# A change to a kernel

A Trainium2 kernel in raw Bass. Each change is traced through the code before it is run; then its result is given, and at the end why.

## The inputs

From the reference program:

~~~python
kernel_name = 'mk_flamingo_gated_d2_seqx_r8_d25e2c'
~~~

The reference program's inputs, by name, type and shape:

~~~text
x: float32 [8, 128, 256]
ctx_2048: float32 [8, 128, 256]
g_xattn: float32 [2]
g_ffn: float32 [2]
L0_xattn_ssm_kernel: float32 [16, 256]
L0_xattn_D: float32 [16]
L0_ffn_w_gate: float32 [256, 64]
L0_ffn_w_shared_up: float32 [256, 128]
L0_ffn_w_shared_down: float32 [64, 256]
L0_ffn_w_up: float32 [64, 256, 64]
L0_ffn_w_down: float32 [64, 32, 256]
L1_xattn_time_decay: float32 [256]
L1_xattn_time_first: float32 [256]
L1_ffn_gate_weight: float32 [8, 256]
L1_ffn_w_gate: float32 [8, 176, 256]
L1_ffn_w_up: float32 [8, 176, 256]
L1_ffn_w_down: float32 [8, 256, 176]
L1_ffn_w_shared_gate: float32 [352, 256]
L1_ffn_w_shared_up: float32 [352, 256]
L1_ffn_w_shared_down: float32 [256, 352]
~~~

## The kernel

This version passes the check below. Parts that the changes do not touch are left out, as marked.

~~~python
from contextlib import ExitStack
import concourse.bass as bass
from concourse import mybir
F32 = mybir.dt.float32
F32R = mybir.dt.float32r
BF16 = mybir.dt.bfloat16
U32 = mybir.dt.uint32
I32 = mybir.dt.int32
ALU = mybir.AluOpType
ACT = mybir.ActivationFunctionType
AX = mybir.AxisListType
P = 128
B, R, C = 8, 128, 256
NT = C // P
HEADS, HD = 16, 8
HG = 4
NHG = HEADS // HG
KW = HD * HD
BLK = NT * HG
LN_EPS = 1e-5
KT = 3
CP = KT * P
# ... lines 23 to 32 left out
WD1 = [ES1 * min(CF1, H1 - a) for a in range(0, H1, CF1)]
CH1 = len(WD1)
UW1 = 2 * sum(WD1)
NK1 = sum(-(-w // P) for w in WD1)
Q1 = CH0 * B
L0 = 4
W0 = NT * UW0 + NK0 * C
NP0 = 16
PC0 = W0 // NP0
NPZ, NPL = 1, 5
GR1 = 4
NU1 = GR1 * B
PCU1 = NT * UW1 // NU1
ND1 = NK1
DPR = 3 * KT
D1_OVER = -(-DPR * C // (2 * CP))
DP0 = ND1 - KT - 1
DOWNS0 = [list(range(a, b)) for a, b in ((0, 0), (0, 0), (0, 2), (2, 4), (4, 7), (7, DP0))]
Z0_POOL = (0, 1, 2, 3)
LAG = 3
Q_END = Q1 + CH1 * B
DOWNS1 = [list(range(DP0 + a, DP0 + b)) for a, b in ((0, 2), (2, 2), (2, 3), (3, ND1 - DP0), (0, 0))]
PIECES0 = (1, 2, 4, 5)
SPLITS0 = (0, 1, 3, 4)
RT0, RT1 = 11, 11
WK = 10
PK = 2
Y0 = 4
S_GATE, S_TD, S_FS = 0, 4, 4 + NT
S_WG0 = S_FS + NT
S_WG1 = S_WG0 + NT * E0
SMALL = S_WG1 + NT * E1
def build(nc, small_d, x, ctx_t, ctx_rev, conv_pad, w0, w1, taps_d, out):
    es = ExitStack()
    with es:
        def sb(name, shape, dt=F32, stack=es):
            return stack.enter_context(nc.sbuf_tensor(name, shape, dt))
        def pb(name, shape):
            return es.enter_context(nc.psum_tensor(name, shape, F32))
        def sem(name):
            return es.enter_context(nc.semaphore(name))
        small = sb("small", [P, SMALL])
        gates_sb = small[:, S_GATE:S_GATE + 4]
        td = small[:, S_TD:S_TD + NT]
        fs = small[:, S_FS:S_FS + NT]
        wg0 = small[:, S_WG0:S_WG1].rearrange("p (t e) -> p t e", t=NT)
        wg1 = small[:, S_WG1:SMALL].rearrange("p (t e) -> p t e", t=NT)
# ... lines 80 to 85 left out
        ident = sb("ident", [P, P])
        tri = sb("tri", [P, P], BF16)
        ones = sb("ones", [P, P], BF16)
        iota0 = sb("iota0", [P, E0])
        nhalf = sb("nhalf", [P, B])
        gt = sb("gt", [P, 4])
        tdc = sb("tdc", [P, NT])
        etd = sb("etd", [P, NT])
        dc = sb("dc", [P, NT])
        umax = sb("umax", [P, NT])
        umin = sb("umin", [P, NT])
        c1 = sb("c1", [P, NT])
        c2 = sb("c2", [P, NT])
        bst = sb("bst", [P, 6])
        mv = sb("mv", [P, 2])
        ve = sb("ve", [P, 1])
        rs = sb("rs", [P, 1])
        xn = sb("xn", [P, C])
        a_stage = ExitStack()
        padded = sb("padded", [HEADS, 3 * P + 1], stack=a_stage)
        bstq = sb("bstq", [P, B, 6], stack=a_stage)
        mvq = sb("mvq", [P, B, 2], stack=a_stage)
# ... lines 108 to 122 left out
        w1u_lo = sb("w1u_lo", [P, NT * UW1], F32R)
        ct = sb("ct", [P, NT, B, R])
        sil = sb("sil", [P, CP])
        av = sb("av", [P, CP])
        hw = sb("hw", [P, 2, CP])
        hT_hi = sb("hT_hi", [P, 2, CP], F32R)
        hT_lo = sb("hT_lo", [P, 2, CP], F32R)
        ek = sb("ek", [P, NT, R])
        ev = sb("ev", [P, NT, R])
        sa = sb("sa", [P, NT, R + 1])
        sb_ = sb("sb_", [P, NT, R + 1])
        xn2 = sb("xn2", [P, C])
        yt = xn2[:, :].rearrange("p (t r) -> p t r", t=NT)
        eq = sb("eq", [P, TOP0, E0])
        xT = sb("xT", [P, NT, R])
        xT_hi = sb("xT_hi", [P, 2, NT, R], F32R)
        xT_lo = sb("xT_lo", [P, 2, NT, R], F32R)
        es0 = sb("es0", [P, E0])
        sc = sb("sc", [P, E0])
# ... lines 142 to 156 left out
        U = [pb(f"U{i}", [P, 2, 512]) for i in range(2)]
        HT = [pb(f"HT{i}", [P, 512]) for i in range(2)]
        DN = pb("DN", [P, 512])
        M0 = pb("M0", [P, 512])
        Y = [U[0][:, 0, :], U[0][:, 1, :], U[1][:, 0, :], U[1][:, 1, :]]
        M = [M0, HT[0], HT[1], DN] + Y
        TURN, LG, PS = M0[:, 0:C], M0[:, C:C + E0], M0[:, C + E0:C + 2 * E0]
        g1 = g[:, :, E0 - E1:E0 - E1 + ES1]
        LG1 = M0[:, C:C + E1]
        def up0(low, t, a, b):
            return (w0_hi, w0_lo)[low][:, t * UW0 + a:t * UW0 + b]
        def up1(low, t, a, b):
            return (w1u_hi, w1u_lo)[low][:, t * UW1 + a:t * UW1 + b]
        def down0(low, k):
            return (w0_hi, w0_lo)[low][:, NT * UW0 + k * C:NT * UW0 + (k + 1) * C]
        def down1_at(k):
            return (k // DPR) * UW0 + (k % DPR) * C
        def down1(low, k):
            return (w0_hi, w0_lo)[low][:, down1_at(k):down1_at(k) + C]
        ctx_in = [sem(f"ctx_in{i}") for i in range(NT)]
        x_in, small_in, ct_in, out_done = sem("x_in"), sem("small_in"), sem("ct_in"), sem("out_done")
        toep0_in, toep_in = sem("toep0_in"), sem("toep_in")
        w0_in = [sem(f"w0_in{i}") for i in range(L0)]
        w1_in = [sem(f"w1_in{i}") for i in range(L0)]
        down1_in = [sem(f"down1_in{j}") for j in range(CH1)]
        pad_in, with_d, taps_out = sem("pad_in"), sem("with_d"), sem("taps_out")
        memset_ok, const_ok, iota_ok = sem("memset_ok"), sem("const_ok"), sem("iota_ok")
        passed_dve, passed_pool = sem("passed_dve"), sem("passed_pool")
        setup_dve, setup_act = sem("setup_dve"), sem("setup_act")
        s0_hi, s0_lo = sem("s0_hi"), sem("s0_lo")
        s1_hi, s1_lo = sem("s1_hi"), sem("s1_lo")
        qstep, qvar_ok, qrstd_ok, qn_ok = sem("qstep"), sem("qvar_ok"), sem("qrstd_ok"), sem("qn_ok")
        qT_ps, qT_ok = sem("qT_ps"), sem("qT_ok")
        z_dve, z_pool, z0_pool = sem("z_dve"), sem("z_pool"), sem("z0_pool")
        conv_ps, oc_ok = sem("conv_ps"), sem("oc_ok")
        prod_ok = sem("prod_ok")
        oT_ps, x1_ok = sem("oT_ps"), sem("x1_ok")
        ln_step, var_ok, rstd_ok, xn_ok = sem("ln_step"), sem("var_ok"), sem("rstd_ok"), sem("xn_ok")
        xT_ps, xT_ok, xT_hi_ok, xT_lo_ok = sem("xT_ps"), sem("xT_ok"), sem("xT_hi_ok"), sem("xT_lo_ok")
        lg_ps, nmx_ok, exp_ok, route, mask_ok = sem("lg_ps"), sem("nmx_ok"), sem("exp_ok"), sem("route"), sem("mask_ok")
        pos_ps, g_ok, run_ok = sem("pos_ps"), sem("g_ok"), sem("run_ok")
        up_ps, sil_ok, av_ok, hw_ok = sem("up_ps"), sem("sil_ok"), sem("av_ok"), sem("hw_ok")
        hT_ps, hT_hi_ok, hT_lo_ok, down_ps = sem("hT_ps"), sem("hT_hi_ok"), sem("hT_lo_ok"), sem("down_ps")
        x2_ok, x4_ok, pad_ok, hpad_ok = sem("x2_ok"), sem("x4_ok"), sem("pad_ok"), sem("hpad_ok")
        ln2_step, var2_ok, rstd2_ok, xn2_ok = sem("ln2_step"), sem("var2_ok"), sem("rstd2_ok"), sem("xn2_ok")
        kT_ps, ek_ok, ev_ok, wk, pk = sem("kT_ps"), sem("ek_ok"), sem("ev_ok"), sem("wk"), sem("pk")
        y_ok, yT_ps, x3_ok = sem("y_ok"), sem("yT_ps"), sem("x3_ok")
        block = es.enter_context(nc.Block())
        def tiles(width):
            return -(-width // P)
        def width0(j, last=False):
            return WD0[j] if j < CH0 else (WD1 if last else WD0)[j - CH0]
        def width1(j):
            return WD1[j % CH1]
        def pieces0(columns):
            return -(-columns // PC0)
        def z_dve_count(hg, h):
            own = [i for i in range(HG) if i not in Z0_POOL]
            return HG + len(own) * (hg - 1) + own.index(h) + 1 if hg else h + 1
        def dyn(t, b):
            if isinstance(b, int):
                return t[:, b]
            return t[:, bass.ds(b, 1)].rearrange("p o c -> p (o c)")
        def ctx_of(b):
            if isinstance(b, int):
                return ct[:, :, b, :]
            return ct[:, :, bass.ds(b, 1), :].rearrange("p t o r -> p t (o r)")
        @block.sync
        def _(sp):
            def toeplitz(hg, signal):
                src = bass.AP(taps_d.tensor, hg * (HG * 3 * P), [[1, P], [3 * P, HG], [1, 2 * P]])
                sp.dma_start(tz[:, hg % 2], src).then_inc(signal, 16)
# ... lines 229 to 261 left out
        def _(pool):
# ... lines 263 to 273 left out
            def z_of(t, hg, h, signal):
                rows = cr[:, t, :, bass.ds(hg * (HG * HD) + h * HD, HD)]
                pool.tensor_tensor(z[:, t, h, :].rearrange("p (b i j) -> p b i j", b=B, i=HD),
                                   rows.unsqueeze(3).to_broadcast([P, B, HD, HD]),
                                   rows.unsqueeze(2).to_broadcast([P, B, HD, HD]), ALU.mult).then_inc(signal, 1)
            def low0(m):
                pool.wait_ge(s0_hi, m + 1)
                at = bass.ds(m * PC0, PC0)
                pool.tensor_tensor(w0_lo[:, at], w0_raw[:, at], w0_hi[:, at].bitcast(F32),
                                   ALU.subtract).then_inc(s0_lo, 1)
# ... lines 284 to 290 left out
            with pool.Fori(0, NHG - 1) as hg:
                for h in range(HG):
                    pool.wait_ge(conv_ps, BLK * hg + NT * (h + 1))
                    z_of(1, hg + 1, h, z_pool)
                    if h in Z0_POOL:
                        z_of(0, hg + 1, h, z0_pool)
                    if h < NPZ:
                        low0(NPZ * hg + h)
            for m in range(NPZ * (NHG - 1), NP0 - NPL):
                low0(m)
            def rstd(n):
                pool.wait_ge(var_ok, n + 1)
                pool.tensor_tensor(rs[:], ve[:], nhalf[:, 0:1], ALU.pow).then_inc(rstd_ok, 1)
            def rstd2(b):
                pool.wait_ge(var2_ok, b + 1)
                pool.tensor_tensor(rs2[:], ve2[:], nhalf[:, 0:1], ALU.pow).then_inc(rstd2_ok, 1)
            def xT_low(n, par):
                pool.wait_ge(xT_hi_ok, n + 1)
                pool.tensor_tensor(xT_lo[:, par], xT[:], xT_hi[:, par].bitcast(F32), ALU.subtract)\
                    .then_inc(xT_lo_ok, 1)
            def weigh(q, par, weights, experts, width):
                pool.wait_ge(av_ok, q + 1)
                if not (isinstance(q, int) and q < 2):
                    pool.wait_ge(hT_ps, q - 1)
                pool.tensor_tensor(hw[:, par, 0:width].rearrange("p (e h) -> p e h", e=experts),
                                   av[:, 0:width].rearrange("p (e h) -> p e h", e=experts),
                                   weights.unsqueeze(2).to_broadcast([P, experts, width // experts]), ALU.mult)\
                    .then_inc(hw_ok, 1)
            def weigh0(q, c, par):
                experts = WD0[c] // H0
                weigh(q, c % 2, g[:, par, c * CE0:c * CE0 + experts], experts, WD0[c])
            def weigh1(q, c, par):
                weigh(q, (CH1 * par + c) % 2, g1[:, par, :], ES1, WD1[c])
            def low_up1(m):
                pool.wait_ge(s1_hi, m + 1)
                at = bass.ds(m * PCU1, PCU1)
                pool.tensor_tensor(w1u_lo[:, at], w1_raw[:, at], w1u_hi[:, at].bitcast(F32),
                                   ALU.subtract).then_inc(s1_lo, 1)
            def own_terms(b):
                pool.wait_ge(ct_in, 16)
                pool.wait_ge(ek_ok, b + 1)
                pool.tensor_tensor(ev[:], ek[:], ctx_of(b), ALU.mult).then_inc(ev_ok, 1)
            def scaled_sum(b, s, count):
                pool.wait_ge(wk, WK * b + count)
                pool.tensor_tensor(s[:, :, 0:R], s[:, :, 0:R], c1[:].unsqueeze(2).to_broadcast([P, NT, R]),
                                   ALU.mult).then_inc(pk, 1)
            def divided(b):
                pool.wait_ge(kT_ps, b + 1)
                pool.sem_inc(passed_pool, 1)
                pool.tensor_copy(yt[:, :, 0:1], ctx_of(b)[:, :, 0:1]).then_inc(y_ok, 1)
                pool.wait_ge(wk, WK * b + WK)
                pool.tensor_tensor(yt[:, :, 1:R], ev[:, :, 1:R], ek[:, :, 1:R], ALU.mult).then_inc(y_ok, 1)
            def low_down1(k):
                pool.wait_ge(s1_hi, NU1 + k + 1)
                at = down1_at(k)
                pool.tensor_tensor(w0_lo[:, at:at + C], w0_raw[:, at:at + C], w0_hi[:, at:at + C].bitcast(F32),
                                   ALU.subtract).then_inc(s1_lo, 1)
            def step0(b, par, first, last):
                q = CH0 * b + LAG
                for k in range(CH0):
                    c, tile_par = (k + LAG) % CH0, par if k < CH0 - LAG else 1 - par
                    if k == 0:
                        if not first:
                            rstd2(b - 1)
                        rstd(b + 1)
                    if k == 1:
                        xT_low(b + 1, 1 - par)
                    if k == 3 and not first:
                        scaled_sum(b - 1, sb_, 2)
                    if k == CH0 - LAG:
                        pool.wait_ge(g_ok, b + 2)
                    if k == 5 and not first:
                        divided(b - 1)
                    (weigh1 if last and c < LAG else weigh0)(q + k, c, tile_par)
                    if k == 2 and not first:
                        own_terms(b - 1)
                    if k == 3 and not first:
                        scaled_sum(b - 1, sa, 4)
                    if last:
                        for m in DOWNS0[k]:
                            low_down1(m)
                    elif first and k > 1:
                        for m in (2 * k - 4, 2 * k - 3):
                            low_up1(m)
                    elif not first and k in PIECES0:
                        low_up1(GR1 * b + (GR1 + PIECES0.index(k)))
            rstd(0)
            low0(NP0 - NPL)
            xT_low(0, 0)
            for m in range(NP0 - NPL + 1, NP0):
                low0(m)
            pool.wait_ge(g_ok, 1)
            for c in range(LAG):
                weigh0(c, c, 0)
            step0(0, 0, True, False)
            with pool.Fori(0, (B - 2) // 2) as i:
                for k in range(2):
                    step0(2 * i + (k + 1), 1 - k, False, False)
            step0(B - 1, 1, False, True)
            def step1(b, par, first, last):
                q = CH1 * b + (Q1 + LAG)
                for k in range(CH1 if not last else CH1 - LAG):
                    if k == 0:
                        if first:
                            rstd2(B - 1)
                        if not last:
                            rstd(b + (B + 1))
                    if k == 1 and not last:
                        xT_low(b + (B + 1), 1 - par)
                    if k == 2 and first:
                        scaled_sum(B - 1, sb_, 2)
                        scaled_sum(B - 1, sa, 4)
                    if k == CH1 - LAG:
                        pool.wait_ge(g_ok, b + (B + 2))
                    if k == 4 and first:
                        divided(B - 1)
                    weigh1(q + k, (k + LAG) % CH1, par if k < CH1 - LAG else 1 - par)
                    if k == 1 and first:
                        own_terms(B - 1)
                    if first:
                        for m in DOWNS1[k]:
                            low_down1(m)
            step1(0, 0, True, False)
            with pool.Fori(0, (B - 2) // 2) as i:
                for k in range(2):
                    step1(2 * i + (k + 1), 1 - k, False, False)
            step1(B - 1, 1, False, True)
        @block.scalar
        def _(act):
            act.wait_ge(small_in, 16)
            act.activation(gt[:], gates_sb, ACT.Tanh).then_inc(setup_act, 1)
            act.wait_ge(setup_dve, 4)
            act.activation(etd[:], tdc[:], ACT.Exp).then_inc(setup_act, 1)
            act.wait_ge(setup_act, 2)
            act.activation(dc[:], etd[:], ACT.Exp, scale=-1.0).then_inc(setup_act, 1)
            act.activation(c1[:], umax[:], ACT.Exp, scale=-1.0).then_inc(setup_act, 1)
            act.activation(c2[:], umin[:], ACT.Exp).then_inc(setup_act, 1)
            for b in range(B):
                act.wait_ge(qT_ps, b + 1)
                act.activation(qt[:, :, b, :], M[b % 4][:, 0:C].rearrange("p (t r) -> p t r", t=NT),
                               ACT.Copy).then_inc(qT_ok, 1)
            for i in range(L0):
                act.wait_ge(w0_in[i], 16)
                for m in range(i * NP0 // L0, (i + 1) * NP0 // L0):
                    at = slice(m * PC0, (m + 1) * PC0)
                    act.activation(w0_hi[:, at], w0_raw[:, at], ACT.Copy).then_inc(s0_hi, 1)
            def turned(n, par):
                act.wait_ge(xT_ps, n + 1)
                act.activation(xT[:].rearrange("p t r -> p (t r)"), TURN, ACT.Copy).then_inc(xT_ok, 1)
                act.activation(xT_hi[:, par].rearrange("p t r -> p (t r)"), TURN, ACT.Copy).then_inc(xT_hi_ok, 1)
            def exp0(b):
                act.wait_ge(lg_ps, b + 1)
                act.activation(es0[:], LG, ACT.Exp, scale=-1.0).then_inc(exp_ok, 1)
            def exp1(b):
                act.wait_ge(nmx_ok, b + 1)
                act.activation(es0[:, 0:E1], LG1, ACT.Exp, bias=nmx[:, 0:1]).then_inc(exp_ok, 1)
            def ek_of(b):
                act.wait_ge(kT_ps, b + 1)
                act.activation(ek[:].rearrange("p t r -> p (t r)"), TURN, ACT.Exp).then_inc(ek_ok, 1)
            def silu(q, par, width):
                act.wait_ge(up_ps, q + 1)
                if not (isinstance(q, int) and q == 0):
                    act.wait_ge(av_ok, q)
                act.activation(sil[:, 0:width], U[par][:, 0, 0:width], ACT.Silu).then_inc(sil_ok, 1)
            def high(q, par, width):
                act.wait_ge(hT_ps, q + 1)
                if not (isinstance(q, int) and q < 2):
                    act.wait_ge(down_ps, q - 1)
                n = tiles(width) * P
                act.activation(hT_hi[:, par, 0:n], HT[par][:, 0:n], ACT.Copy).then_inc(hT_hi_ok, 1)
            def split_up1(m):
                at = bass.ds(m * PCU1, PCU1)
                act.activation(w1u_hi[:, at], w1_raw[:, at], ACT.Copy).then_inc(s1_hi, 1)
            def split_down1(k):
                if k % KT == 0:
                    act.wait_ge(down1_in[k // KT], 16)
                at = down1_at(k)
                act.activation(w0_hi[:, at:at + C], w0_raw[:, at:at + C], ACT.Copy).then_inc(s1_hi, 1)
            def step0(b, par, first, last):
                q = CH0 * b + LAG
                for k in range(CH0):
                    silu(q + k, (k + LAG) % 2, width0(k + LAG, last))
                    if k == 1:
                        turned(b + 1, 1 - par)
                    high(q + (k - 2), (k + LAG) % 2, width0(k + 1, last))
                    if last:
                        for m in DOWNS0[k]:
                            split_down1(m)
                    elif first and k > 1:
                        if k == 2:
                            act.wait_ge(w1_in[0], 16)
                        for m in (2 * k - 4, 2 * k - 3):
                            split_up1(m)
                    elif not first and k in SPLITS0:
                        split_up1(GR1 * b + (GR1 + SPLITS0.index(k)))
                    if k == 1:
                        if last:
                            exp1(0)
                        else:
                            exp0(b + 1)
                        if not first:
                            ek_of(b - 1)
# ... lines 493 to 529 left out
        def _(pe):
            def turn(dst, src):
                return pe.transpose(dst, src, ident[:])
            pe.wait_ge(const_ok, 4)
            def q_turn(b):
                pe.wait_ge(qn_ok, b + 1)
                if b >= 4:
                    pe.wait_ge(qT_ok, b - 3)
                for t in range(NT):
                    mm = turn(M[b % 4][:, t * P:(t + 1) * P], qn[:, b, t * P:(t + 1) * P])
                mm.then_inc(qT_ps, 1)
# ... lines 541 to 575 left out
            def pre(n):
                pe.wait_ge(xn_ok, n + 1)
                for t in range(NT):
                    mm = turn(TURN[:, t * P:(t + 1) * P], xn[:, t * P:(t + 1) * P])
                mm.then_inc(xT_ps, 1)
            def logits(n, w, dst):
                pe.wait_ge(xT_hi_ok, n + 1)
                if not (isinstance(n, int) and n == 0):
                    pe.wait_ge(exp_ok, n)
                for t in range(NT):
                    mm = pe.matmul(dst, xT[:, t, :], w[:, t, :], start=(t == 0), stop=(t == NT - 1))
                mm.then_inc(lg_ps, 1)
            def places(b):
                pe.wait_ge(mask_ok, b + 1)
                pe.wait_ge(run_ok, b + 1)
                pe.matmul(PS, tri[:], maskb[:], start=True, stop=False)
                pe.matmul(PS, ones[:], run[:], start=False, stop=True).then_inc(pos_ps, 1)
# ... lines 593 to 611 left out
            def turn_h(q, par, width):
                pe.wait_ge(hw_ok, q + 1)
                if not (isinstance(q, int) and q < 2):
                    pe.wait_ge(hT_lo_ok, q - 1)
                for k in range(tiles(width)):
                    mm = turn(HT[par][:, k * P:(k + 1) * P], hw[:, par, k * P:(k + 1) * P])
                mm.then_inc(hT_ps, 1)
            def down(q, par, c, widths, w, free=None):
                n, chunks = tiles(widths[c]), len(widths)
                if isinstance(q, int) and q < CH0:
# ... lines 622 to 632 left out
            def kT(b):
                pe.wait_ge(xn2_ok, b + 1)
                pe.wait_ge(xT_hi_ok, b + 3)
                for t in range(NT):
                    mm = turn(TURN[:, t * P:(t + 1) * P], xn2[:, t * P:(t + 1) * P])
                mm.then_inc(kT_ps, 1)
            def yT(b):
                pe.wait_ge(y_ok, 2 * b + 2)
                for t in range(NT):
                    mm = turn(TURN[:, t * P:(t + 1) * P], yt[:, t, :])
                mm.then_inc(yT_ps, 1)
            def step0(b, par, first, last):
                q = CH0 * b + LAG
                for k in range(CH0):
                    c = (k + LAG) % CH0
                    if k < CH0 - LAG:
                        up(q + k, b, par, c, c % 2, up0, WD0)
                    elif last:
                        if c == 0:
                            pe.wait_ge(s1_lo, NU1)
                        up(q + k, b + 1, 1 - par, c, c % 2, up1, WD1)
                    else:
                        up(q + k, b + 1, 1 - par, c, c % 2, up0, WD0)
                    turn_h(q + (k - 2), c % 2, width0(k + 1, last))
                    if k == 1:
                        pre(b + 1)
                    down(q + (k - LAG), (c + 1) % 2, k, WD0, down0, (x2_ok, b) if k == 0 and not first else None)
                    if k == 1:
                        if not first:
                            kT(b - 1)
                        logits(b + 1, wg1 if last else wg0, LG1 if last else LG)
                    if k == CH0 - LAG and not last:
                        places(b + 1)
                if not first:
                    yT(b - 1)
# ... lines 668 to 679 left out
            def step1(b, par, first, last):
                q = CH1 * b + (Q1 + LAG)
                for k in range(CH1 if not last else CH1 - LAG):
# ... lines 683 to 690 left out
                    down(q + (k - LAG), 1 - upar, k, WD1, down1,
                         None if k else (x2_ok, B) if first else (x4_ok, b))
                    if k == 1:
                        if first:
# ... lines 695 to 710 left out
        def _(dve):
            def after(ins, s, value):
                ins.then_inc(s, 1)
                dve.wait_ge(s, value)
                dve.sem_inc(passed_dve, 1)
            dve.wait_ge(pad_in, 16)
            dve.tensor_tensor(padded[:, P - 1:P], padded[:, P - 1:P], padded[:, 3 * P:3 * P + 1], ALU.add)\
                .then_inc(with_d, 1)
            dve.wait_ge(iota_ok, 1)
            dve.tensor_copy(iota0[:], iota_i[:]).then_inc(setup_dve, 1)
            dve.sem_inc(prod_ok, Y0)
            def z_of(hg, h):
                rows = cr[:, 0, :, bass.ds(hg * (HG * HD) + h * HD, HD)]
                dve.tensor_tensor(z[:, 0, h, :].rearrange("p (b i j) -> p b i j", b=B, i=HD),
                                  rows.unsqueeze(3).to_broadcast([P, B, HD, HD]),
                                  rows.unsqueeze(2).to_broadcast([P, B, HD, HD]), ALU.mult).then_inc(z_dve, 1)
            dve.wait_ge(ctx_in[0], 16)
            for h in range(HG):
                z_of(0, h)
            dve.wait_ge(x_in, 16)
            for b in range(B):
                dve.bn_stats(bstq[:, b, :], xs[:, b, :]).then_inc(qstep, 1)
            dve.wait_ge(qstep, B)
            for b in range(B):
                dve.bn_aggr(mvq[:, b, :], bstq[:, b, :]).then_inc(qstep, 1)
            dve.wait_ge(qstep, 2 * B)
            dve.tensor_scalar(veq[:], mvq[:, :, 1], LN_EPS, None, ALU.add).then_inc(qvar_ok, 1)
            dve.wait_ge(small_in, 16)
            dve.tensor_scalar(umax[:], fs, 0.0, None, ALU.max).then_inc(setup_dve, 1)
            dve.tensor_scalar(umin[:], fs, 0.0, None, ALU.min).then_inc(setup_dve, 1)
            dve.tensor_scalar(tdc[:], td, 80.0, None, ALU.min).then_inc(setup_dve, 1)
            dve.wait_ge(qrstd_ok, 1)
            for b in range(B):
                dve.tensor_scalar(qn[:, b, :], xs[:, b, :], mvq[:, b, 0:1], rsq[:, b:b + 1],
                                  ALU.subtract, ALU.mult).then_inc(qn_ok, 1)
            dve.wait_ge(qT_ok, B)
            def sum_rows(hg, k):
                h, t = k // NT, k % NT
                dve.wait_ge(prod_ok, BLK * hg + (k + 1 + Y0))
                dve.tensor_reduce(oc[:, t, :, bass.ds(hg * (HG * HD) + h * HD, HD)],
                                  prod[:, k % 4, :].rearrange("p (b i j) -> p b j i", b=B, i=HD),
                                  AX.X, ALU.add).then_inc(oc_ok, 1)
            def step(hg, last):
                for k in range(BLK):
# ... lines 755 to 759 left out
                    dve.tensor_tensor(prod[:, k % 4, :].rearrange("p (b i j) -> p b i j", b=B, i=HD),
                                      Y[k % Y0].rearrange("p (b i j) -> p b i j", b=B, i=HD),
                                      q.unsqueeze(3).to_broadcast([P, B, HD, HD]), ALU.mult)\
                        .then_inc(prod_ok, 1)
                    if t == NT - 1 and not last and h not in Z0_POOL:
# ... lines 765 to 772 left out
            def tile_of(b):
                return dyn(xs, b)
            def stats(n, b, ready, count):
                dve.wait_ge(ready, count)
                dve.sem_inc(passed_dve, 1)
                after(dve.bn_stats(bst[:], tile_of(b)), ln_step, 2 * n + 1)
                after(dve.bn_aggr(mv[:], bst[:]), ln_step, 2 * n + 2)
                dve.tensor_scalar(ve[:], mv[:, 1:2], LN_EPS, None, ALU.add).then_inc(var_ok, 1)
            def normed(n, b):
                if not (isinstance(n, int) and n == 0):
                    dve.wait_ge(xT_ps, n)
                dve.wait_ge(rstd_ok, n + 1)
                dve.tensor_scalar(xn[:], tile_of(b), mv[:, 0:1], rs[:, 0:1], ALU.subtract, ALU.mult)\
                    .then_inc(xn_ok, 1)
            def add_conv(b):
                dve.wait_ge(oT_ps, b + 1)
                dve.scalar_tensor_tensor(out=xs[:, b, :], in0=M[b][:, 0:C], scalar=gt[:, 0:1],
                                         in1=xs[:, b, :], op0=ALU.mult, op1=ALU.add).then_inc(x1_ok, 1)
            dve.wait_ge(setup_act, 5)
            add_conv(0)
            stats(0, 0, x1_ok, 1)
            add_conv(1)
            add_conv(2)
            normed(0, 0)
            for b in range(3, B):
                add_conv(b)
            dve.memset(run[:], 0.0).then_inc(run_ok, 1)
            dve.memset(sa[:, :, 0:1], 0.0).then_inc(pad_ok, 1)
            dve.memset(sb_[:, :, 0:1], 1.0).then_inc(pad_ok, 1)
            dve.memset(g[:, :, E0:ES0], 1.0).then_inc(pad_ok, 1)
            dve.wait_ge(pad_ok, 3)
            def best(top, experts, at):
                after(dve.max(v8[:], sc[:, 0:experts]), route, at + 1)
                after(dve.max_index(i8[:], v8[:], sc[:, 0:experts]), route, at + 2)
                after(dve.tensor_copy(f8[:], i8[:]), route, at + 3)
                dve.tensor_tensor(eq[:, 0:top, 0:experts],
                                  iota0[:, 0:experts].unsqueeze(1).to_broadcast([P, top, experts]),
                                  f8[:, 0:top].unsqueeze(2).to_broadcast([P, top, experts]),
                                  ALU.is_equal).then_inc(route, 1)
            def chosen(top, experts, at):
                dve.wait_ge(route, at + 4)
                after(dve.tensor_reduce(mask[:, 0:experts], eq[:, 0:top, 0:experts].rearrange("p k e -> p e k"),
                                        AX.X, ALU.add), route, at + 5)
            def route0(b):
                at = RT0 * b
                dve.wait_ge(exp_ok, b + 1)
                after(dve.tensor_scalar(sc[:], es0[:], 1.0, None, ALU.add), route, at + 1)
                after(dve.reciprocal(sc[:], sc[:]), route, at + 2)
                best(TOP0, E0, at + 2)
            def chosen0(b):
                chosen(TOP0, E0, RT0 * b + 2)
                dve.tensor_copy(maskb[:], mask[:]).then_inc(mask_ok, 1)
            def scores0(b):
                at = RT0 * b + 7
                dve.tensor_tensor(msc[:], mask[:], sc[:], ALU.mult).then_inc(route, 1)
                dve.tensor_reduce(den[:], v8[:, 0:TOP0], AX.X, ALU.add).then_inc(route, 1)
                dve.wait_ge(route, at + 2)
                dve.reciprocal(rden[:], den[:]).then_inc(route, 1)
            def weights0(b, par):
                at = RT0 * b + 10
                dve.wait_ge(pos_ps, b + 1)
                if not (isinstance(b, int) and b == 0):
                    dve.wait_ge(hw_ok, CH0 * b - CH0 + 1)
                dve.wait_ge(route, at)
                after(dve.scalar_tensor_tensor(out=g[:, par, 0:E0], in0=PS, scalar=float(CAP0), in1=msc[:],
                                               op0=ALU.is_lt, op1=ALU.mult), route, at + 1)
                dve.tensor_scalar(g[:, par, 0:E0], g[:, par, 0:E0], rden[:, 0:1], None, ALU.mult).then_inc(g_ok, 1)
                dve.tensor_tensor(run[:], run[:], maskb[:], ALU.add).then_inc(run_ok, 1)
            def logit_max(b):
                dve.wait_ge(lg_ps, b + (B + 1))
                dve.tensor_reduce(nmx[:], LG1, AX.X, ALU.max, negate=True).then_inc(nmx_ok, 1)
            def route1(b):
                at = RT1 * b + RT0 * B
                dve.wait_ge(exp_ok, b + (B + 1))
                after(dve.tensor_reduce(den[:], es0[:, 0:E1], AX.X, ALU.add), route, at + 1)
                after(dve.reciprocal(rden[:], den[:]), route, at + 2)
                after(dve.tensor_scalar(sc[:, 0:E1], es0[:, 0:E1], rden[:, 0:1], None, ALU.mult), route, at + 3)
                best(TOP1, E1, at + 3)
            def weights1(b, par):
                at = RT1 * b + RT0 * B
                chosen(TOP1, E1, at + 3)
                dve.tensor_tensor(msc[:, 0:E1], mask[:, 0:E1], sc[:, 0:E1], ALU.mult).then_inc(route, 1)
                dve.tensor_reduce(den[:], v8[:, 0:TOP1], AX.X, ALU.add).then_inc(route, 1)
                dve.wait_ge(route, at + 10)
                after(dve.reciprocal(rden[:], den[:]), route, at + 11)
                dve.tensor_scalar(g1[:, par, 0:E1], msc[:, 0:E1], rden[:, 0:1], None, ALU.mult).then_inc(g_ok, 1)
            def act_of(q, par, width):
                dve.wait_ge(sil_ok, q + 1)
                if not (isinstance(q, int) and q == 0):
                    dve.wait_ge(hw_ok, q)
                dve.tensor_tensor(av[:, 0:width], sil[:, 0:width], U[par][:, 1, 0:width], ALU.mult).then_inc(av_ok, 1)
            def low(q, par, width):
                dve.wait_ge(hT_hi_ok, q + 1)
                n = tiles(width) * P
                dve.tensor_tensor(hT_lo[:, par, 0:n], HT[par][:, 0:n], hT_hi[:, par, 0:n].bitcast(F32),
                                  ALU.subtract).then_inc(hT_lo_ok, 1)
            def add(q, b, gate, done):
                dve.wait_ge(down_ps, q)
                dve.scalar_tensor_tensor(out=tile_of(b), in0=DN[:, 0:C], scalar=gt[:, gate:gate + 1],
                                         in1=tile_of(b), op0=ALU.mult, op1=ALU.add).then_inc(done, 1)
            def stats2(b):
                dve.wait_ge(x2_ok, b + 1)
                dve.sem_inc(passed_dve, 1)
                after(dve.bn_stats(bst2[:], tile_of(b)), ln2_step, 2 * b + 1)
            def variance2(b):
                after(dve.bn_aggr(mv2[:], bst2[:]), ln2_step, 2 * b + 2)
                dve.tensor_scalar(ve2[:], mv2[:, 1:2], LN_EPS, None, ALU.add).then_inc(var2_ok, 1)
            def normed2(b):
                dve.wait_ge(rstd2_ok, b + 1)
                dve.tensor_scalar(xn2[:], tile_of(b), mv2[:, 0:1], rs2[:, 0:1], ALU.subtract, ALU.mult)\
                    .then_inc(xn2_ok, 1)
            def scan(b, dst, src, ready):
                dve.wait_ge(*ready)
                for t in range(NT):
                    dve.tensor_tensor_scan(dst[:, t, 1:R + 1], dc[:, t:t + 1].to_broadcast([P, R]),
                                           src[:, t, :], 0.0, ALU.mult, ALU.add).then_inc(wk, 1)
            def with_own(b, own, s, count):
                dve.wait_ge(pk, PK * b + count)
                for t in range(NT):
                    dve.scalar_tensor_tensor(out=own[:, t, :], in0=own[:, t, :], scalar=c2[:, t:t + 1],
                                             in1=s[:, t, 0:R], op0=ALU.mult, op1=ALU.add).then_inc(wk, 1)
            def inverse(b, t):
                dve.wait_ge(wk, WK * b + 6)
                dve.reciprocal(ek[:, t, :], ek[:, t, :]).then_inc(wk, 1)
            def add_y(b):
                dve.wait_ge(yT_ps, b + 1)
                dve.scalar_tensor_tensor(out=tile_of(b), in0=TURN, scalar=gt[:, 1:2],
                                         in1=tile_of(b), op0=ALU.mult, op1=ALU.add).then_inc(x3_ok, 1)
            def step0(b, par, first, last):
                q = CH0 * b + LAG
                def act(k):
                    act_of(q + k, (k + LAG) % 2, width0(k + LAG, last))
                def low_of(k):
                    low(q + (k - 2), (k + LAG) % 2, width0(k + 1, last))
                if not first:
                    stats2(b - 1)
                    variance2(b - 1)
                if last:
                    stats(B, 0, x3_ok, 1)
                else:
                    stats(b + 1, b + 1, x1_ok, B)
                act(0)
                if not first:
                    normed2(b - 1)
                normed(b + 1, 0 if last else b + 1)
                low_of(0)
                act(1)
                low_of(1)
                if last:
                    logit_max(0)
                    route1(0)
                else:
                    route0(b + 1)
                act(2)
                low_of(2)
                if last:
                    weights1(0, 1 - par)
                else:
                    chosen0(b + 1)
                if not first:
                    scan(b - 1, sb_, ek, (ek_ok, b))
                if not last:
                    scores0(b + 1)
                act(3)
                if not first:
                    scan(b - 1, sa, ev, (ev_ok, b))
                low_of(3)
                if not first:
                    with_own(b - 1, ek, sb_, 1)
                if not first:
                    inverse(b - 1, 0)
                if not last:
                    weights0(b + 1, 1 - par)
                act(4)
                low_of(4)
                if not first:
                    inverse(b - 1, 1)
                    with_own(b - 1, ev, sa, 2)
                act(5)
                low_of(5)
                add(q + LAG, b, 2, x2_ok)
                if not first:
                    add_y(b - 1)
            route0(0)
            chosen0(0)
            scores0(0)
            weights0(0, 0)
# ... lines 960 to 967 left out
            def step1(b, par, first, last):
                q = CH1 * b + (Q1 + LAG)
                last_b = B - 1
                def act(k):
                    act_of(q + k, (CH1 * par + LAG + k) % 2, width1(k + LAG))
                def low_of(k):
                    low(q + (k - 2), (CH1 * par + LAG + k) % 2, width1(k + 1))
                if first:
                    stats2(last_b)
                    variance2(last_b)
                if not last:
                    stats(b + (B + 1), b + 1, x3_ok, b + 2)
                act(0)
                if first:
                    normed2(last_b)
                if not last:
                    normed(b + (B + 1), b + 1)
                low_of(0)
                act(1)
                low_of(1)
                if last:
                    low_of(2)
                    low_of(3)
                    add(Q_END, b, 3, x4_ok)
                    return
                logit_max(b + 1)
                if first:
                    scan(last_b, sb_, ek, (ek_ok, B))
                route1(b + 1)
                if first:
                    scan(last_b, sa, ev, (ev_ok, B))
                low_of(2)
                weights1(b + 1, 1 - par)
                act(2)
                if first:
                    with_own(last_b, ek, sb_, 1)
                    inverse(last_b, 0)
                act(3)
                low_of(3)
                if first:
                    inverse(last_b, 1)
                    with_own(last_b, ev, sa, 2)
                act(4)
                low_of(4)
                add(q + 2, b, 3, x4_ok)
                if first:
                    add_y(last_b)
            step1(0, 0, True, False)
            with dve.Fori(0, (B - 2) // 2) as i:
                for k in range(2):
                    step1(2 * i + (k + 1), 1 - k, False, False)
            step1(B - 1, 1, False, True)
_SHAPE = (B, R, C)
def kernel(x, ctx_2048, g_xattn, g_ffn, L0_xattn_ssm_kernel, L0_xattn_D, L0_ffn_w_gate, L0_ffn_w_shared_up,
# ... lines 1022 to 1028 left out
    def channels_first(a):
        return a.reshape(NT, P, -1).transpose(1, 0, 2).reshape(P, -1)
    def rows_first(a):
        return a.reshape(-1, P, C).transpose(1, 0, 2).reshape(P, -1)
# ... lines 1033 to 1039 left out
    def gate_value(gate, value, widths):
        ends = np.cumsum(widths)
        return channels_first(np.concatenate([w[:, e - n:e] for e, n in zip(ends, widths) for w in (gate, value)],
                                             axis=1))
    def padded_rows(w):
        return rows_first(np.concatenate([w, np.zeros((-len(w) % P, C), f32)]))
# ... lines 1046 to 1051 left out
    def by_chunk(experts, shared):
        w = np.concatenate([experts, shared]).reshape(ES1, H1, C)
        return [w[:, a:a + CF1].reshape(-1, C) for a in range(0, H1, CF1)]
# ... lines 1055 to 1058 left out
    def on_all(a):
        return np.broadcast_to(np.asarray(a).reshape(1, -1), (P, np.size(a)))
# ... lines 1061 to 1068 left out
    args = [nc.dram_tensor(k, v.shape, F32, kind="ExternalInput").ap() for k, v in arrays.items()]
    args.append(nc.dram_tensor("taps_with_d", (HEADS, 3 * P), F32, kind="Internal").ap())
    args.append(nc.dram_tensor("out_x", _SHAPE, F32, kind="ExternalOutput").ap())
# ... lines 1072 to 1075 left out
~~~

## The check

Each version is built for the chip and then run in the instruction-level simulator with its race detector on. The run must end, and the outputs must be finite and agree with the reference within bounds. A version can fail by a data race, a semaphore race, a deadlock, NaN or inf, wrong values, a read of memory that it has not written, or a refusal by the build. The simulator fills memory that was never written with NaN and refuses most reads of bytes that still belong to an earlier tile.

## Change 1, to the kernel above

~~~diff
--- before.py
+++ after.py
@@ -39,7 +39,7 @@
 W0 = NT * UW0 + NK0 * C
 NP0 = 16
 PC0 = W0 // NP0
-NPZ, NPL = 1, 5
+NPZ, NPL = 1, 6
 GR1 = 4
 NU1 = GR1 * B
 PCU1 = NT * UW1 // NU1
@@ -55,8 +55,7 @@
 PIECES0 = (1, 2, 4, 5)
 SPLITS0 = (0, 1, 3, 4)
 RT0, RT1 = 11, 11
-WK = 10
-PK = 2
+EK, EV, WK = 4, 2, 8
 Y0 = 4
 S_GATE, S_TD, S_FS = 0, 4, 4 + NT
 S_WG0 = S_FS + NT
@@ -92,10 +91,8 @@
         tdc = sb("tdc", [P, NT])
         etd = sb("etd", [P, NT])
         dc = sb("dc", [P, NT])
-        umax = sb("umax", [P, NT])
+        nmax = sb("nmax", [P, NT])
         umin = sb("umin", [P, NT])
-        c1 = sb("c1", [P, NT])
-        c2 = sb("c2", [P, NT])
         bst = sb("bst", [P, 6])
         mv = sb("mv", [P, 2])
         ve = sb("ve", [P, 1])
@@ -129,6 +126,8 @@
         hT_lo = sb("hT_lo", [P, 2, CP], F32R)
         ek = sb("ek", [P, NT, R])
         ev = sb("ev", [P, NT, R])
+        own_k = sb("own_k", [P, NT, R])
+        own_v = sb("own_v", [P, NT, R])
         sa = sb("sa", [P, NT, R + 1])
         sb_ = sb("sb_", [P, NT, R + 1])
         xn2 = sb("xn2", [P, C])
@@ -199,7 +198,7 @@
         hT_ps, hT_hi_ok, hT_lo_ok, down_ps = sem("hT_ps"), sem("hT_hi_ok"), sem("hT_lo_ok"), sem("down_ps")
         x2_ok, x4_ok, pad_ok, hpad_ok = sem("x2_ok"), sem("x4_ok"), sem("pad_ok"), sem("hpad_ok")
         ln2_step, var2_ok, rstd2_ok, xn2_ok = sem("ln2_step"), sem("var2_ok"), sem("rstd2_ok"), sem("xn2_ok")
-        kT_ps, ek_ok, ev_ok, wk, pk = sem("kT_ps"), sem("ek_ok"), sem("ev_ok"), sem("wk"), sem("pk")
+        kT_ps, ek_ok, ev_ok, wk = sem("kT_ps"), sem("ek_ok"), sem("ev_ok"), sem("wk")
         y_ok, yT_ps, x3_ok = sem("y_ok"), sem("yT_ps"), sem("x3_ok")
         block = es.enter_context(nc.Block())
         def tiles(width):
@@ -326,20 +325,17 @@
                 at = bass.ds(m * PCU1, PCU1)
                 pool.tensor_tensor(w1u_lo[:, at], w1_raw[:, at], w1u_hi[:, at].bitcast(F32),
                                    ALU.subtract).then_inc(s1_lo, 1)
-            def own_terms(b):
+            def with_values(b):
                 pool.wait_ge(ct_in, 16)
-                pool.wait_ge(ek_ok, b + 1)
+                pool.wait_ge(ek_ok, EK * b + EK)
                 pool.tensor_tensor(ev[:], ek[:], ctx_of(b), ALU.mult).then_inc(ev_ok, 1)
-            def scaled_sum(b, s, count):
-                pool.wait_ge(wk, WK * b + count)
-                pool.tensor_tensor(s[:, :, 0:R], s[:, :, 0:R], c1[:].unsqueeze(2).to_broadcast([P, NT, R]),
-                                   ALU.mult).then_inc(pk, 1)
+                pool.tensor_tensor(own_v[:], own_k[:], ctx_of(b), ALU.mult).then_inc(ev_ok, 1)
             def divided(b):
                 pool.wait_ge(kT_ps, b + 1)
                 pool.sem_inc(passed_pool, 1)
                 pool.tensor_copy(yt[:, :, 0:1], ctx_of(b)[:, :, 0:1]).then_inc(y_ok, 1)
                 pool.wait_ge(wk, WK * b + WK)
-                pool.tensor_tensor(yt[:, :, 1:R], ev[:, :, 1:R], ek[:, :, 1:R], ALU.mult).then_inc(y_ok, 1)
+                pool.tensor_tensor(yt[:, :, 1:R], own_v[:, :, 1:R], ek[:, :, 1:R], ALU.mult).then_inc(y_ok, 1)
             def low_down1(k):
                 pool.wait_ge(s1_hi, NU1 + k + 1)
                 at = down1_at(k)
@@ -355,17 +351,13 @@
                         rstd(b + 1)
                     if k == 1:
                         xT_low(b + 1, 1 - par)
-                    if k == 3 and not first:
-                        scaled_sum(b - 1, sb_, 2)
                     if k == CH0 - LAG:
                         pool.wait_ge(g_ok, b + 2)
                     if k == 5 and not first:
                         divided(b - 1)
                     (weigh1 if last and c < LAG else weigh0)(q + k, c, tile_par)
                     if k == 2 and not first:
-                        own_terms(b - 1)
-                    if k == 3 and not first:
-                        scaled_sum(b - 1, sa, 4)
+                        with_values(b - 1)
                     if last:
                         for m in DOWNS0[k]:
                             low_down1(m)
@@ -377,11 +369,12 @@
             rstd(0)
             low0(NP0 - NPL)
             xT_low(0, 0)
-            for m in range(NP0 - NPL + 1, NP0):
-                low0(m)
+            low0(NP0 - NPL + 1)
+            low0(NP0 - NPL + 2)
             pool.wait_ge(g_ok, 1)
             for c in range(LAG):
                 weigh0(c, c, 0)
+                low0(NP0 - LAG + c)
             step0(0, 0, True, False)
             with pool.Fori(0, (B - 2) // 2) as i:
                 for k in range(2):
@@ -397,16 +390,13 @@
                             rstd(b + (B + 1))
                     if k == 1 and not last:
                         xT_low(b + (B + 1), 1 - par)
-                    if k == 2 and first:
-                        scaled_sum(B - 1, sb_, 2)
-                        scaled_sum(B - 1, sa, 4)
                     if k == CH1 - LAG:
                         pool.wait_ge(g_ok, b + (B + 2))
                     if k == 4 and first:
                         divided(B - 1)
                     weigh1(q + k, (k + LAG) % CH1, par if k < CH1 - LAG else 1 - par)
                     if k == 1 and first:
-                        own_terms(B - 1)
+                        with_values(B - 1)
                     if first:
                         for m in DOWNS1[k]:
                             low_down1(m)
@@ -423,8 +413,6 @@
             act.activation(etd[:], tdc[:], ACT.Exp).then_inc(setup_act, 1)
             act.wait_ge(setup_act, 2)
             act.activation(dc[:], etd[:], ACT.Exp, scale=-1.0).then_inc(setup_act, 1)
-            act.activation(c1[:], umax[:], ACT.Exp, scale=-1.0).then_inc(setup_act, 1)
-            act.activation(c2[:], umin[:], ACT.Exp).then_inc(setup_act, 1)
             for b in range(B):
                 act.wait_ge(qT_ps, b + 1)
                 act.activation(qt[:, :, b, :], M[b % 4][:, 0:C].rearrange("p (t r) -> p t r", t=NT),
@@ -446,7 +434,11 @@
                 act.activation(es0[:, 0:E1], LG1, ACT.Exp, bias=nmx[:, 0:1]).then_inc(exp_ok, 1)
             def ek_of(b):
                 act.wait_ge(kT_ps, b + 1)
-                act.activation(ek[:].rearrange("p t r -> p (t r)"), TURN, ACT.Exp).then_inc(ek_ok, 1)
+                act.wait_ge(setup_dve, 4)
+                for dst, bias in ((ek, nmax), (own_k, umin)):
+                    for t in range(NT):
+                        act.activation(dst[:, t, :], TURN[:, t * R:(t + 1) * R], ACT.Exp, bias=bias[:, t:t + 1])\
+                            .then_inc(ek_ok, 1)
             def silu(q, par, width):
                 act.wait_ge(up_ps, q + 1)
                 if not (isinstance(q, int) and q == 0):
@@ -736,7 +728,7 @@
             dve.wait_ge(qstep, 2 * B)
             dve.tensor_scalar(veq[:], mvq[:, :, 1], LN_EPS, None, ALU.add).then_inc(qvar_ok, 1)
             dve.wait_ge(small_in, 16)
-            dve.tensor_scalar(umax[:], fs, 0.0, None, ALU.max).then_inc(setup_dve, 1)
+            dve.tensor_scalar(nmax[:], fs, 0.0, -1.0, ALU.max, ALU.mult).then_inc(setup_dve, 1)
             dve.tensor_scalar(umin[:], fs, 0.0, None, ALU.min).then_inc(setup_dve, 1)
             dve.tensor_scalar(tdc[:], td, 80.0, None, ALU.min).then_inc(setup_dve, 1)
             dve.wait_ge(qrstd_ok, 1)
@@ -788,7 +780,7 @@
                 dve.wait_ge(oT_ps, b + 1)
                 dve.scalar_tensor_tensor(out=xs[:, b, :], in0=M[b][:, 0:C], scalar=gt[:, 0:1],
                                          in1=xs[:, b, :], op0=ALU.mult, op1=ALU.add).then_inc(x1_ok, 1)
-            dve.wait_ge(setup_act, 5)
+            dve.wait_ge(setup_act, 3)
             add_conv(0)
             stats(0, 0, x1_ok, 1)
             add_conv(1)
@@ -886,13 +878,16 @@
                 for t in range(NT):
                     dve.tensor_tensor_scan(dst[:, t, 1:R + 1], dc[:, t:t + 1].to_broadcast([P, R]),
                                            src[:, t, :], 0.0, ALU.mult, ALU.add).then_inc(wk, 1)
-            def with_own(b, own, s, count):
-                dve.wait_ge(pk, PK * b + count)
-                for t in range(NT):
-                    dve.scalar_tensor_tensor(out=own[:, t, :], in0=own[:, t, :], scalar=c2[:, t:t + 1],
-                                             in1=s[:, t, 0:R], op0=ALU.mult, op1=ALU.add).then_inc(wk, 1)
+            def denominator(b):
+                dve.wait_ge(wk, WK * b + 2)
+                dve.wait_ge(ev_ok, EV * b + 1)
+                dve.tensor_tensor(ek[:], own_k[:], sb_[:, :, 0:R], ALU.add).then_inc(wk, 1)
+            def numerator(b):
+                dve.wait_ge(wk, WK * b + 6)
+                dve.wait_ge(ev_ok, EV * b + EV)
+                dve.tensor_tensor(own_v[:], own_v[:], sa[:, :, 0:R], ALU.add).then_inc(wk, 1)
             def inverse(b, t):
-                dve.wait_ge(wk, WK * b + 6)
+                dve.wait_ge(wk, WK * b + 3)
                 dve.reciprocal(ek[:, t, :], ek[:, t, :]).then_inc(wk, 1)
             def add_y(b):
                 dve.wait_ge(yT_ps, b + 1)
@@ -930,24 +925,24 @@
                 else:
                     chosen0(b + 1)
                 if not first:
-                    scan(b - 1, sb_, ek, (ek_ok, b))
+                    scan(b - 1, sb_, ek, (ek_ok, b * EK))
+                    denominator(b - 1)
                 if not last:
                     scores0(b + 1)
                 act(3)
                 if not first:
-                    scan(b - 1, sa, ev, (ev_ok, b))
+                    inverse(b - 1, 0)
                 low_of(3)
                 if not first:
-                    with_own(b - 1, ek, sb_, 1)
-                if not first:
-                    inverse(b - 1, 0)
+                    scan(b - 1, sa, ev, (ev_ok, EV * b - 1))
                 if not last:
                     weights0(b + 1, 1 - par)
                 act(4)
+                if not first:
+                    numerator(b - 1)
                 low_of(4)
                 if not first:
                     inverse(b - 1, 1)
-                    with_own(b - 1, ev, sa, 2)
                 act(5)
                 low_of(5)
                 add(q + LAG, b, 2, x2_ok)
@@ -992,21 +987,21 @@
                     return
                 logit_max(b + 1)
                 if first:
-                    scan(last_b, sb_, ek, (ek_ok, B))
+                    scan(last_b, sb_, ek, (ek_ok, B * EK))
                 route1(b + 1)
                 if first:
-                    scan(last_b, sa, ev, (ev_ok, B))
+                    denominator(last_b)
                 low_of(2)
                 weights1(b + 1, 1 - par)
                 act(2)
                 if first:
-                    with_own(last_b, ek, sb_, 1)
                     inverse(last_b, 0)
+                    scan(last_b, sa, ev, (ev_ok, B * EV - 1))
+                    numerator(last_b)
                 act(3)
                 low_of(3)
                 if first:
                     inverse(last_b, 1)
-                    with_own(last_b, ev, sa, 2)
                 act(4)
                 low_of(4)
                 add(q + 2, b, 3, x4_ok)
~~~

### Trace

1. Inventory, in diff order.
   - Constants: `NPL` 5→6; `WK` 10→8; `EK`=4, `EV`=2; `PK` gone.
   - Buffers: `umax`→`nmax`; `c1`, `c2` gone; `own_k`, `own_v` added, each `[P, NT, R]`; semaphore `pk` gone.
   - Pool: `with_values` replaces `own_terms`; `scaled_sum` gone; `divided` reads `own_v`; the last `low0` pieces move between the first `weigh0` calls.
   - ACT: two setup Exps gone; `ek_of` becomes four biased Exps reading `TURN`.
   - DVE: `nmax`; `setup_act` wait 5→3; `denominator`, `numerator`; `inverse` threshold; new order in `step0` and `step1`.

2. Algebra. Formerly the denominator was `ek*c2 + s*c1`, with c1 = exp(-max(fs,0)) and c2 = exp(min(fs,0)). Now `ek` = exp(k - max(fs,0)), `own_k` = exp(k + min(fs,0)), and the scan is linear with initial 0.0, so the scaled input gives the scaled sum. `tensor_scalar(nmax[:], fs, 0.0, -1.0, ALU.max, ALU.mult)` gives -max(fs,0), the sign required. `own_v` = own_k·ctx plus `sa` is the numerator. In column 0 `sb_` holds 1.0 and `sa` holds 0.0, so the values are finite there, and `yt[:, :, 0:1]` comes from `ctx_of` in any case. The values agree.

3. Setup counts. `setup_dve` gets `iota0`, `nmax`, `umin`, `tdc`: four increments, all from DVE. `ek_of` waits for 4, so both bias tensors are written. `setup_act` gets `gt`, `etd`, `dc`: three, and DVE waits 3 before the first use of `gt` and long before `dc` is scanned. A wait left at 5 would hang; the printed one was changed.

4. Operands of `ek_of`. `TURN[:, t * R:(t + 1) * R]` is 128 fp32 columns of M0, and `bias[:, t:t+1]` is a `[P,1]` fp32 operand in SBUF. The Trainium skill, on ScalarE, allows a per-partition bias pointer applied before the function. Legal, with SBUF output.

5. `wk` by hand for item 0 (`step0` of b=1). Scan of `sb_`: 1, 2. `denominator` waits 2, makes 3. `inverse(0)` waits 3, makes 4. Scan of `sa`: 5, 6. `numerator` waits 6, makes 7. `inverse(1)` makes 8. `divided(0)` waits 8. Item 3 starts at 24 and ends at 32, which is `WK*3+8`. Item 7, in `step1(first)`: 58, 59, 60, 62, 63, then 64 = `WK*7+8`. Only DVE increments `wk`.

6. `ek_ok` and `ev_ok`. `scan(b - 1, sb_, ek, (ek_ok, b * EK))` at b=1 waits 4: all four Exps. At b=7 it waits 28, and in `step1` 32. `with_values(b-1)` waits the same totals. The `sa` scan waits `EV*b-1`: 1 at b=1, 13 at b=7, 15 in `step1`, each being the first `ev_ok` of its item. `numerator` waits 2, 14, 16. Each semaphore has one incrementing engine, so no wait can be met by another's increment.

7. Can `denominator` overwrite `ek` while it is still read? The scan's read is closed by `wk` ≥ +2. Pool's `ev` product reads `ek` too; `dve.wait_ge(ev_ok, EV * b + 1)` closes that. Pool's second product reads only `own_k`, which `denominator` also only reads. `numerator` rewrites `own_v` after `ev_ok` reaches `EV*b+EV`.

8. Reuse for the next item. PE's `yT(b)` waits `y_ok` 2b+2, and `kT(b+1)` follows it on PE; `ek_of(b+1)` waits for that `kT_ps`. `y_ok` follows `wk` +8, hence every earlier read of `ek`, `own_k`, `ev`, `sa` and `sb_`, and the second `y_ok` follows Pool's read of `own_v` and `ek` in `divided`. ACT's writes of `ek` and `own_k`, and then Pool's writes of `ev` and `own_v`, are ordered after the old reads.

9. Four reads of M0 in place of one: can PE write that bank meanwhile? In `step0`, `exp0(b+1)` precedes `ek_of(b-1)` and waits for `lg_ps`, so the logits are done. `places(b+1)` writes PS in the same bank and waits for `mask_ok`, which `chosen0` gives after `act(2)` and `low_of(2)`. Those wait for `sil_ok` q+3 and `hT_hi_ok` q+1, from ACT instructions issued after `ek_of`. The Trainium skill states that ScalarE's queue is strict FIFO, so the longer `ek_of` delays `places` as well. `yT` comes later through `y_ok`. DVE's `weights0` reads PS after `denominator`, hence after `ek_ok`. On the last trip `exp1(0)` waits `nmx_ok`, so `logit_max` has finished reading. ACT's placement of `ek_of` in `step1` is left out.

10. Does the earlier `denominator` wait form a cycle? DVE stands before `scores0` and needs Pool's `with_values(b-1)` at k=2, after `weigh0(q+2)`. That needs `av_ok` q+3, already given by `act(2)`, and `hT_ps` q+1, from PE's turn at k=2. That turn needs `hT_lo_ok` q-1, given by `low_of(0)`. Pool's `g_ok` wait comes at k=3, after `with_values`. PE's `places` is at k=3 and its `mask_ok` was given before. No cycle. At k=5 `divided` waits `wk` +8, which needs `low_of(4)`; its inputs come from `weigh0` at k≤4, already issued.

11. `step1(first)`. `denominator` stands where the `ev` scan stood, needing Pool's k=1 `with_values`. Pool's k=3 `g_ok` or k=4 `divided` waits come afterwards. `inverse(0)`, the `sa` scan and `numerator` then wait only on `wk` and `ev_ok`.

12. The `low0` pieces. The loop gives 0 to 2, the range 3 to 9, then 10, 11, 12, and 13, 14, 15 after the three `weigh0` calls: each once and in order. Question: does a prologue `up` need pieces 13 to 15 and so block `weigh0(0)`? The up weights end at `NT*UW0` = 4S columns, S being the sum of `WD0`, and the down weights add at least 2S; so up needs at most two thirds of 16 pieces, that is 11. Thirteen are ready. The first `down` runs in `step0(0)`, and Pool's three calls come before its own `step0(0)` in its order. The waits in `up` and `down` that use `pieces0` are left out; no printed line contradicts this.

13. Space grows by about 2 KiB per partition, and the total cannot be formed. Buffers after `ek` shift over any closed `a_stage` area. `xT`, `eq`, `sa` and the like are first written after `add_conv` work that follows the convolution. The SP lines are left out.

14. Forecast. The riskiest new access is the four-part M0 read of `ek_of` beside `places`; the `sil_ok` and `hT_hi_ok` waits before `mask_ok` close it. Next is `denominator`'s overwrite of `ek`, closed by its `ev_ok` wait. No printed line leads to a failure, and what risk remains lies in the hidden `s0_lo` waits and the space. A pass is expected.

Verdict before the run: it passes the check (chance of passing: 87 in 100).

### Result

The version passed the check.

## Why change 1 passed

A near version failed with a data race:

~~~text
RaceCondition: Single-core race (core 0)
WRITE(own_k) without proper synchronization with prior op READ(own_k) which is Pool instruction #87, but this WRITE is only synchronized with Pool instructions through #83.
Prior Instruction I-360 :  PL TensorTensor out=[dt.float32@own_v_set:[[256, 128], [1, 256]]] in=[dt.float32@own_k_set:[[256, 128], [1, 256]], dt.float32@ct_set:R[Pool_tmp_358][[2048, 128], [1024, 2], [1, 128]]] op=AluOpType.mult  update:S[ev_ok]++1
[cut]
~~~

From that version to this one (the hunks that bear on the fault; 3 others are left out):

~~~diff
--- before.py
+++ after.py
@@ -336,5 +336,5 @@
                 pool.tensor_copy(yt[:, :, 0:1], ctx_of(b)[:, :, 0:1]).then_inc(y_ok, 1)
                 pool.wait_ge(wk, WK * b + WK)
-                pool.tensor_tensor(yt[:, :, 1:R], own_v[:, :, 1:R], own_k[:, :, 1:R], ALU.mult).then_inc(y_ok, 1)
+                pool.tensor_tensor(yt[:, :, 1:R], own_v[:, :, 1:R], ek[:, :, 1:R], ALU.mult).then_inc(y_ok, 1)
             def low_down1(k):
                 pool.wait_ge(s1_hi, NU1 + k + 1)
@@ -879,12 +879,15 @@
                     dve.tensor_tensor_scan(dst[:, t, 1:R + 1], dc[:, t:t + 1].to_broadcast([P, R]),
                                            src[:, t, :], 0.0, ALU.mult, ALU.add).then_inc(wk, 1)
-            def with_own(b, own, s, count):
-                dve.wait_ge(wk, WK * b + count)
-                if own is own_v:
-                    dve.wait_ge(ev_ok, EV * b + EV)
-                dve.tensor_tensor(own[:], own[:], s[:, :, 0:R], ALU.add).then_inc(wk, 1)
+            def denominator(b):
+                dve.wait_ge(wk, WK * b + 2)
+                dve.wait_ge(ev_ok, EV * b + 1)
+                dve.tensor_tensor(ek[:], own_k[:], sb_[:, :, 0:R], ALU.add).then_inc(wk, 1)
+            def numerator(b):
+                dve.wait_ge(wk, WK * b + 6)
+                dve.wait_ge(ev_ok, EV * b + EV)
+                dve.tensor_tensor(own_v[:], own_v[:], sa[:, :, 0:R], ALU.add).then_inc(wk, 1)
             def inverse(b, t):
                 dve.wait_ge(wk, WK * b + 3)
-                dve.reciprocal(own_k[:, t, :], own_k[:, t, :]).then_inc(wk, 1)
+                dve.reciprocal(ek[:, t, :], ek[:, t, :]).then_inc(wk, 1)
             def add_y(b):
                 dve.wait_ge(yT_ps, b + 1)
@@ -924,5 +927,5 @@
                 if not first:
                     scan(b - 1, sb_, ek, (ek_ok, b * EK))
-                    with_own(b - 1, own_k, sb_, 2)
+                    denominator(b - 1)
                 if not last:
                     scores0(b + 1)
@@ -988,5 +991,5 @@
                 route1(b + 1)
                 if first:
-                    with_own(last_b, own_k, sb_, 2)
+                    denominator(last_b)
                 low_of(2)
                 weights1(b + 1, 1 - par)
~~~

The change could most easily have broken where DVE turns a Pool operand into the denominator. Pool's `with_values` reads `ek` for `ev` and then `own_k` for `own_v`, each product adding one to `ev_ok`.

The passing `denominator` reads `own_k` and writes `ek`. Its `dve.wait_ge(ev_ok, EV * b + 1)` puts the overwrite after the only Pool product that reads the old `ek`; the product in `divided` reads the finished `ek`, after `wk` reaches `WK * b + WK`. Pool's second product may still be running, but it shares `own_k` with DVE only as a read. `wk` at `WK * b + 2` covers the scan's own read of `ek`.

The near version wrote `own_k` in place through `with_own`. Its `ev_ok` wait stood under `if own is own_v`, so the `own_k` call waited on `wk` alone. The message names Pool's READ of `own_k` in I-360, the product into `own_v` that raises `ev_ok`. The cut message does not show the writer; likely it is DVE's `with_own(b - 1, own_k, sb_, 2)`.

The rule comes from the message and the code: an overwrite must be ordered after another engine's read of those bytes. The Trainium skill's architecture page likewise says engines run in parallel and synchronize only through semaphores.

The trace in hindsight. The forecast was right. Step 7 decided it: it asked whether `denominator` can overwrite `ek` while Pool reads, and quoted the `ev_ok` wait.

Step 11 is false in "Pool's k=3 `g_ok`": `add(q + 2, ...)` and the five entries of `DOWNS1` give CH1 = 5, so `k == CH1 - LAG` is k=2. That still follows `with_values` at k=1, so the order stands. Step 7's "reads only `own_k`" omits `ctx_of(b)`, which the second product also reads; `denominator` does not write it.

The other counts recompute, including `wk` 64, `ev_ok` 16 and thirteen ready pieces. Steps 9, 12 and 13 left doubts on hidden lines: ACT's `step1`, the `pieces0` waits and the space. The pass settles these for the build and simulator; a chip was not run.

To carry over. When an elementwise result is moved in place onto a buffer that another engine also reads, list every product reading the old contents of that buffer and check that the overwrite is ordered after the last of them, for instance by a wait for the count it raises.
